# First version of a hand-synchronised four-engine kernel for two chained LoRA residual layers, with split float32r matmuls

A Trainium2 kernel in raw Bass, reviewed for correctness before it was run.

## The reference

~~~python
import numpy as np
import jax
import jax.numpy as jnp
def _softmax(x, axis=-1):
    return jax.nn.softmax(x, axis=axis)
def _gelu(x):
    return jax.nn.gelu(x, approximate=True)
def _silu(x):
    return jax.nn.silu(x)
def _sigmoid(x):
    return jax.nn.sigmoid(x)
def _layernorm(x, axis=-1, eps=1e-05):
    m = jnp.mean(x, axis=axis, keepdims=True)
    v = jnp.var(x, axis=axis, keepdims=True)
    return (x - m) / jnp.sqrt(v + eps)
def _scatter_add(tgt, idx, src, axis=0):
    return tgt.at[idx].add(src)
def _segment_sum(src, seg, n):
    return jax.ops.segment_sum(src, seg, n)
kernel_name = 'mk_cond_resid_d2_seqx_r2_b44e0b'
def setup_inputs(seed: int=0):
    np.random.seed(seed)
    _w = jnp.asarray
    def _rec_inputs():
        import jax
        import jax.numpy as jnp
        _rk = jax.random.key(seed)
        x = -0.000125 + 0.9999 * jax.random.normal(jax.random.fold_in(_rk, 1), (8, 512, 2048), jnp.float32)
        _lenS = 512 - jax.random.randint(jax.random.fold_in(_rk, 7), (8,), 0, max(1, 512 // 4) + 1, jnp.int32)
        _lenS2 = 512 - jax.random.randint(jax.random.fold_in(_rk, 8), (8,), 0, max(1, 512 // 4) + 1, jnp.int32)
        itok_B_3_7 = jax.random.randint(jax.random.fold_in(_rk, 11), (8,), 3, 8, jnp.int32)
        itok_B_0_15 = jax.random.randint(jax.random.fold_in(_rk, 12), (8,), 0, 16, jnp.int32)
        return (x, itok_B_3_7, itok_B_0_15)
    x, itok_B_3_7, itok_B_0_15 = _rec_inputs()
    def _L0_cond_setup():
        import jax, jax.numpy as jnp
        import numpy as np
        RANK = 16
        ALPHA = 16.0
        SCALING = ALPHA / RANK
        N_ADAPTERS = 8
        IN_F = 2048
        OUT_F = 2048
        BATCH = 4
        SEQ = 1024
        key = jax.random.key(seed)
        kx, ka, kb, ki = jax.random.split(key, 4)
        x = jax.random.normal(kx, (BATCH, SEQ, IN_F), dtype=jnp.float32)
        A = jax.random.normal(ka, (N_ADAPTERS, OUT_F, RANK), dtype=jnp.float32) * 0.02
        B = jax.random.normal(kb, (N_ADAPTERS, RANK, IN_F), dtype=jnp.float32) * 0.02
        adapter_ids = jax.random.randint(ki, (BATCH,), 0, N_ADAPTERS, dtype=jnp.int32)
        return {'x': x, 'A': A, 'B': B, 'adapter_ids': adapter_ids}
    _L0_cond_all = _L0_cond_setup()
    _L0_cond_in = {k: v for k, v in _L0_cond_all.items() if k in ('A', 'B')}
    del _L0_cond_all
    def _L1_cond_setup():
        import jax, jax.numpy as jnp
        import numpy as np
        SCALING = 16.0 / 16
        key = jax.random.key(seed)
        k1, k2, k3, k4, k5 = jax.random.split(key, 5)
        B, S, D_IN, D_OUT, R, N_ADPT = (8, 1024, 2048, 2048, 16, 16)
        x = jax.random.normal(k1, (B, S, D_IN), dtype=jnp.float32)
        adapter_indices = jax.random.randint(k2, (B,), 0, N_ADPT, dtype=jnp.int32)
        W = jax.random.normal(k3, (D_IN, D_OUT), dtype=jnp.float32) * 0.02
        lora_A = jax.random.normal(k4, (N_ADPT, D_IN, R), dtype=jnp.float32) * 0.02
        lora_B = jax.random.normal(k5, (N_ADPT, R, D_OUT), dtype=jnp.float32) * 0.02
        return {'x': x, 'adapter_indices': adapter_indices, 'W': W, 'lora_A': lora_A, 'lora_B': lora_B}
    _L1_cond_all = _L1_cond_setup()
    _L1_cond_in = {k: v for k, v in _L1_cond_all.items() if k in ('W', 'lora_A', 'lora_B')}
    del _L1_cond_all
    return {'x': x, 'itok_B_3_7': itok_B_3_7, 'itok_B_0_15': itok_B_0_15, 'L0_cond_A': _L0_cond_in['A'], 'L0_cond_B': _L0_cond_in['B'], 'L1_cond_W': _L1_cond_in['W'], 'L1_cond_lora_A': _L1_cond_in['lora_A'], 'L1_cond_lora_B': _L1_cond_in['lora_B']}
def reference(x, itok_B_3_7, itok_B_0_15, L0_cond_A, L0_cond_B, L1_cond_W, L1_cond_lora_A, L1_cond_lora_B):
    import jax
    import jax.numpy as jnp
    def _L0_cond_ref(x, A, B, adapter_ids):
        import jax, jax.numpy as jnp
        import numpy as np
        RANK = 16
        ALPHA = 16.0
        SCALING = ALPHA / RANK
        N_ADAPTERS = 8
        IN_F = 2048
        OUT_F = 2048
        BATCH = 4
        SEQ = 1024
        B_sel = B[adapter_ids]
        A_sel = A[adapter_ids]
        Bx = jnp.einsum('bni,bri->bnr', x, B_sel)
        out = jnp.einsum('bnr,bor->bno', Bx, A_sel)
        return out * SCALING
    def _L1_cond_ref(x, adapter_indices, W, lora_A, lora_B):
        import jax, jax.numpy as jnp
        import numpy as np
        SCALING = 16.0 / 16
        base_out = jnp.einsum('bsi,io->bso', x, W)
        A = lora_A[adapter_indices]
        Bm = lora_B[adapter_indices]
        xr = jnp.einsum('bsi,bir->bsr', x, A)
        lora_out = jnp.einsum('bsr,bro->bso', xr, Bm)
        return base_out + lora_out * SCALING
    x = x + _L0_cond_ref(x, L0_cond_A, L0_cond_B, itok_B_3_7)
    x = x + _L1_cond_ref(x, itok_B_0_15, L1_cond_W, L1_cond_lora_A, L1_cond_lora_B)
    return x
_drawn_inputs = setup_inputs
def setup_inputs(seed=0):
    import zlib
    import numpy as np
    out = dict(_drawn_inputs(seed))
    spreads = {}
    factors = {}
    for name, (base, spread) in spreads.items():
        noise = np.random.default_rng([zlib.crc32(name.encode()), seed]).standard_normal(out[name].shape)
        drawn = base * np.exp(spread * noise) if base else spread * noise
        out[name] = jnp.asarray(drawn.astype(out[name].dtype))
    for name, factor in factors.items():
        out[name] = (out[name] * factor).astype(out[name].dtype)
    return out
~~~

## The kernel

A first version; none has passed the check yet.

The kernel computes h = x + A·(B·x) and then y = h + h·W + lora(h) for eight batches, with features on partitions and the adapters picked by indices loaded at run time. Every fp32 operand is split into a rounded float32r high part and a low remainder, so that fast matmuls keep close to fp32 accuracy. The low-rank factors are stacked in four 32-row bands, so one matmul forms all four cross products. While TensorE runs the main product of batch b, the other engines prepare h for batch b+1 through double buffers ordered by counting semaphores.

~~~python
from contextlib import ExitStack
import concourse.bass as bass
from concourse import mybir
F32 = mybir.dt.float32
F32R = mybir.dt.float32r
I32 = mybir.dt.int32
ALU = mybir.AluOpType
P = 128
def lora_residual_program(nc, xT, ids0, ids1, A0, B0, W, A1, B1, yT):
    NB = ids0.shape[1]
    NA0, R, D = A0.shape
    NA1 = B1.shape[0]
    C = D // P
    N = xT.shape[3]
    HALF = C // 2
    REP = P // R
    BANDS = 4
    BAND = P // BANDS
    LEAD = 5
    with ExitStack() as ctx:
        def sb(name, shape, dt=F32):
            return ctx.enter_context(nc.sbuf_tensor(name, shape, dt))
        def pb(name, shape):
            return ctx.enter_context(nc.psum_tensor(name, shape, F32))
        def sem(name):
            return ctx.enter_context(nc.semaphore(name))
        h_hi = [sb(f"h_hi{i}", [P, C, N], F32R) for i in range(2)]
        h_lo = [sb(f"h_lo{i}", [P, C, N], F32R) for i in range(2)]
        w_raw = [sb(f"w_raw{i}", [P, C + 1, P]) for i in range(2)]
        w_hi = [sb(f"w_hi{i}", [P, C + 1, P], F32R) for i in range(2)]
        w_lo = [sb(f"w_lo{i}", [P, C, P], F32R) for i in range(2)]
        xh = [sb(f"xh{i}", [P, 2, N]) for i in range(2)]
        b_raw = sb("b_raw", [P, C, R])
        a1_raw = sb("a1_raw", [P, C, R])
        b_stk = [sb(f"b_stk{i}", [P, 2, BANDS, 2, R], F32R) for i in range(2)]
        a1_stk = [sb(f"a1_stk{i}", [P, 2, BANDS, 2, R], F32R) for i in range(2)]
        a_raw = [sb(f"a_raw{i}", [P, 2 * P]) for i in range(2)]
        a_stk = [sb(f"a_stk{i}", [P, 2 * P], F32R) for i in range(2)]
        bx_stk = sb("bx_stk", [P, N], F32R)
        xr_stk = sb("xr_stk", [P, N], F32R)
        y_out = [sb(f"y_out{i}", [P, N]) for i in range(2)]
        ids = sb("ids", [1, 2, NB], I32)
        y_ps = [pb(f"y_ps{i}", [P, N]) for i in range(2)]
        hd_ps = pb("hd_ps", [P, 2, N])
        bx_ps = pb("bx_ps", [P, N])
        xr_ps = pb("xr_ps", [P, N])
        ids_loaded = sem("ids_loaded")
        w_loaded = [sem(f"w_loaded{i}") for i in range(2)]
        x_loaded = [sem(f"x_loaded{i}") for i in range(2)]
        a_loaded = [sem(f"a_loaded{i}") for i in range(2)]
        b_loaded = sem("b_loaded")
        a1_loaded = sem("a1_loaded")
        y_stored = [sem(f"y_stored{i}") for i in range(2)]
        w_hi_done = sem("w_hi_done")
        w_lo_done = sem("w_lo_done")
        main_done = sem("main_done")
        y_hi_added = sem("y_hi_added")
        y_done = sem("y_done")
        b_hi_done = sem("b_hi_done")
        x_hi_done = sem("x_hi_done")
        a_hi_done = sem("a_hi_done")
        a_lo_done = sem("a_lo_done")
        a1_hi_done = sem("a1_hi_done")
        x_joined = sem("x_joined")
        hd_done = sem("hd_done")
        h_added = sem("h_added")
        h_hi_done = sem("h_hi_done")
        lo_done = sem("lo_done")
        prep_mm_done = sem("prep_mm_done")
        bx_hi_done = sem("bx_hi_done")
        bx_lo_done = sem("bx_lo_done")
        xr_hi_done = sem("xr_hi_done")
        xr_lo_done = sem("xr_lo_done")
        bx_zeroed = sem("bx_zeroed")
        xr_zeroed = sem("xr_zeroed")
        block = ctx.enter_context(nc.Block())
        def two(chunk):
            return bass.ds(chunk, 2)
        @block.sync
        def _(sp):
            sp.dma_start(ids[:, 0, :], ids0).then_inc(ids_loaded, 16)
            sp.dma_start(ids[:, 1, :], ids1).then_inc(ids_loaded, 16)
            sp.wait_ge(ids_loaded, 32)
            def id0(b):
                return sp.value_load(ids[0:1, 0, bass.ds(b, 1)], min_val=0, max_val=NA0 - 1)
            def id1(b):
                return sp.value_load(ids[0:1, 1, bass.ds(b, 1)], min_val=0, max_val=NA1 - 1)
            def rows_rep(dst, src):
                return dst, src.unsqueeze(0).broadcast_to([REP, R, src.shape[-1]])
            def load_w(b, j, u, a1, first=False):
                if not first:
                    sp.wait_ge(w_lo_done, b * C + j - 1)
                sp.dma_start(w_raw[u][:, 0:C, :], W[bass.ds(j, 1), :, :, :].rearrange("a p c n -> (a p) c n")
                             ).then_inc(w_loaded[u], 16)
                dst, src = rows_rep(w_raw[u][:, C, :], B1[bass.ds(a1, 1), :, bass.ds(j * P, P)]
                                    .rearrange("a r n -> (a r) n"))
                sp.dma_start(dst, src).then_inc(w_loaded[u], 16)
            def load_x(bp, j, u, first=False):
                if not first:
                    sp.wait_ge(lo_done, bp * C + j - 1)
                sp.dma_start(xh[u][:, :, :], xT[bass.ds(bp * HALF + j, 1), :, :, :]
                             .rearrange("a p c n -> (a p) c n")).then_inc(x_loaded[u], 16)
            def load_a(bp, k, u, a0, first=False):
                if not first:
                    sp.wait_ge(a_lo_done, bp * HALF + k - 1)
                dst, src = rows_rep(a_raw[u][:, :], A0[bass.ds(a0, 1), :, bass.ds(k * 2 * P, 2 * P)]
                                    .rearrange("a r n -> (a r) n"))
                sp.dma_start(dst, src).then_inc(a_loaded[u], 16)
            def load_b(bp, a0, first=False):
                if not first:
                    sp.wait_ge(lo_done, bp * C - HALF)
                sp.dma_start(b_raw[:, :, :], B0[bass.ds(a0, 1), :, :, :].rearrange("a p c r -> (a p) c r")
                             ).then_inc(b_loaded, 16)
            def load_a1(bp, a1, first=False):
                if not first:
                    sp.wait_ge(lo_done, bp * C)
                sp.dma_start(a1_raw[:, :, :], A1[bass.ds(a1, 1), :, :, :].rearrange("a p c r -> (a p) c r")
                             ).then_inc(a1_loaded, 16)
            def store_y(s, u):
                sp.wait_ge(y_done, s + 1)
                sp.dma_start(yT[bass.ds(s, 1), :, :].rearrange("a p n -> (a p) n"), y_out[u][:, :]
                             ).then_inc(y_stored[u], 16)
            a0, a1 = id0(0), id1(0)
            load_b(0, a0, first=True)
            for u in range(2):
                load_x(0, u, u, first=True)
            load_a1(0, a1, first=True)
            for u in range(2):
                load_a(0, u, u, a0, first=True)
            for u in range(2):
                load_w(0, u, u, a1, first=True)
            with sp.Fori(1, HALF // 2) as jj:
                for u in range(2):
                    load_x(0, 2 * jj + u, u)
            with sp.Fori(1, HALF // 2) as kk:
                for u in range(2):
                    load_a(0, 2 * kk + u, u, a0)
            def batch(b, prep=True, first=False):
                a1_now = id1(b)
                if prep:
                    a0, a1 = id0(b + 1), id1(b + 1)
                    load_b(b + 1, a0)
                def slot(jj, u, kind):
                    j = 2 * jj + u
                    if not (first and isinstance(j, int) and j < 2):
                        load_w(b, j, u, a1_now)
                    if kind == "x":
                        load_x(b + 1, j, u)
                    elif kind == "h":
                        load_a(b + 1, j - HALF, u, a0)
                    if not (first and isinstance(j, int) and j < 3):
                        store_y(b * C + j - 3, 1 - u)
                ahead = 2 if first else 0
                for jj in range(ahead):
                    for u in range(2):
                        slot(jj, u, "x")
                if prep:
                    with sp.Fori(ahead, HALF // 2) as jj:
                        for u in range(2):
                            slot(jj, u, "x")
                    load_a1(b + 1, a1)
                    with sp.Fori(HALF // 2, HALF) as jj:
                        for u in range(2):
                            slot(jj, u, "h")
                else:
                    with sp.Fori(0, HALF) as jj:
                        for u in range(2):
                            slot(jj, u, None)
            batch(0, first=True)
            with sp.Fori(1, NB - 1) as b:
                batch(b)
            batch(NB - 1, prep=False)
            for s in range(NB * C - 3, NB * C):
                store_y(s, s % 2)
            for u in range(2):
                sp.wait_ge(y_stored[u], 16 * (NB * C // 2))
        @block.scalar
        def _(act):
            def split_w(s, u, first=False):
                act.wait_ge(w_loaded[u], (s - u) * 16 + 32)
                if not first:
                    act.wait_ge(main_done, s - 1)
                act.copy(w_hi[u][:, :, :], w_raw[u][:, :, :]).then_inc(w_hi_done, 1)
            def split_cols(stk, raw, k, u, done):
                act.copy(stk[u][:, :, :, 0, :],
                         raw[:, two(k), :].unsqueeze(2).broadcast_to([P, 2, BANDS, R])).then_inc(done, 1)
            def x_step(bp, par, j, u, first=False):
                q = bp * C + j
                act.wait_ge(b_loaded, bp * 16 + 16)
                if not first:
                    act.wait_ge(prep_mm_done, q - 1)
                split_cols(b_stk, b_raw, 2 * j, u, b_hi_done)
                act.wait_ge(x_loaded[u], (bp * HALF + j - u) * 8 + 16)
                act.copy(h_hi[par][:, two(2 * j), :], xh[u][:, :, :]).then_inc(x_hi_done, 1)
            def bx_split(bp):
                act.wait_ge(prep_mm_done, bp * C + HALF)
                act.copy(bx_stk[:, :], bx_ps[:, :]).then_inc(bx_hi_done, 1)
            def h_step(bp, par, j, u):
                q, k = bp * C + j, j - HALF
                act.wait_ge(a_loaded[u], (bp * HALF + k - u) * 8 + 16)
                act.wait_ge(prep_mm_done, q - 1)
                act.copy(a_stk[u][:, :], a_raw[u][:, :]).then_inc(a_hi_done, 1)
                act.wait_ge(a1_loaded, bp * 16 + 16)
                split_cols(a1_stk, a1_raw, 2 * k, u, a1_hi_done)
                act.wait_ge(h_added, bp * HALF + k + 1)
                act.copy(h_hi[par][:, two(2 * k), :], xh[u][:, :, :]).then_inc(h_hi_done, 1)
            def xr_split(b):
                act.wait_ge(prep_mm_done, b * C + C)
                act.wait_ge(main_done, b * C)
                act.copy(xr_stk[:, :], xr_ps[:, :]).then_inc(xr_hi_done, 1)
            for u in range(2):
                x_step(0, 0, u, u, first=True)
            split_w(0, 0, first=True)
            with act.Fori(1, HALF // 2) as jj:
                for u in range(2):
                    x_step(0, 0, 2 * jj + u, u)
            bx_split(0)
            with act.Fori(HALF // 2, HALF) as jj:
                for u in range(2):
                    h_step(0, 0, 2 * jj + u, u)
            def batch(b, par, prep=True):
                xr_split(b)
                if prep:
                    act.wait_ge(y_done, b * C)
                    with act.Fori(0, HALF // 2) as jj:
                        for u in range(2):
                            j = 2 * jj + u
                            split_w(b * C + j + 1, 1 - u)
                            x_step(b + 1, 1 - par, j, u)
                    bx_split(b + 1)
                    with act.Fori(HALF // 2, HALF) as jj:
                        for u in range(2):
                            j = 2 * jj + u
                            split_w(b * C + j + 1, 1 - u)
                            h_step(b + 1, 1 - par, j, u)
                else:
                    split_w(b * C + 1, 1)
                    with act.Fori(1, HALF) as jj:
                        for u in range(2):
                            split_w(b * C + 2 * jj + u, u)
            with act.Fori(0, NB // 2 - 1) as pair:
                for par in range(2):
                    batch(2 * pair + par, par)
            batch(NB - 2, 0)
            batch(NB - 1, 1, prep=False)
        @block.vector
        def _(dve):
            def split_w(s, u):
                dve.wait_ge(w_hi_done, s + 1)
                dve.tensor_tensor(w_hi[u][P // 2:P, C, :], w_raw[u][P // 2:P, C, :],
                                  w_hi[u][P // 2:P, C, :].bitcast(F32), ALU.subtract)
                dve.tensor_tensor(w_lo[u][:, :, :], w_raw[u][:, 0:C, :],
                                  w_hi[u][:, 0:C, :].bitcast(F32), ALU.subtract).then_inc(w_lo_done, 1)
            def split_cols(stk, raw, k, u):
                dve.tensor_tensor(stk[u][:, :, :, 1, :],
                                  raw[:, two(k), :].unsqueeze(2).broadcast_to([P, 2, BANDS, R]),
                                  stk[u][:, :, :, 0, :].bitcast(F32), ALU.subtract)
            def split_bands(b, stk, ps, done, zeroed):
                for band in (1, 3):
                    rows = slice(band * BAND, (band + 1) * BAND)
                    last = dve.tensor_tensor(stk[rows, :], ps[rows, :], stk[rows, :].bitcast(F32), ALU.subtract)
                last.then_inc(done, 1)
                dve.wait_ge(done, b + 1)
                dve.memset(ps[:, :], 0.0).then_inc(zeroed, 1)
            def x_step(bp, par, j, u):
                dve.wait_ge(b_hi_done, bp * HALF + j + 1)
                split_cols(b_stk, b_raw, 2 * j, u)
                dve.wait_ge(x_hi_done, bp * HALF + j + 1)
                dve.tensor_tensor(h_lo[par][:, two(2 * j), :], xh[u][:, :, :],
                                  h_hi[par][:, two(2 * j), :].bitcast(F32), ALU.subtract).then_inc(lo_done, 1)
            def bx_split(bp):
                dve.wait_ge(bx_hi_done, bp + 1)
                split_bands(bp, bx_stk, bx_ps, bx_lo_done, bx_zeroed)
            def h_step(bp, par, j, u):
                k = j - HALF
                n = bp * HALF + k
                dve.wait_ge(lo_done, bp * C + HALF)
                dve.tensor_tensor(xh[u][:, :, :], h_hi[par][:, two(2 * k), :].bitcast(F32),
                                  h_lo[par][:, two(2 * k), :].bitcast(F32), ALU.add).then_inc(x_joined, 1)
                dve.wait_ge(a_hi_done, n + 1)
                dve.tensor_tensor(a_stk[u][P // 2:P, :], a_raw[u][P // 2:P, :],
                                  a_stk[u][P // 2:P, :].bitcast(F32), ALU.subtract).then_inc(a_lo_done, 1)
                dve.wait_ge(a1_hi_done, n + 1)
                split_cols(a1_stk, a1_raw, 2 * k, u)
                dve.wait_ge(x_joined, n + 1)
                dve.wait_ge(hd_done, n + 1)
                dve.tensor_tensor(xh[u][:, :, :], hd_ps[:, :, :], xh[u][:, :, :], ALU.add).then_inc(h_added, 1)
                dve.wait_ge(h_hi_done, n + 1)
                dve.tensor_tensor(h_lo[par][:, two(2 * k), :], xh[u][:, :, :],
                                  h_hi[par][:, two(2 * k), :].bitcast(F32), ALU.subtract).then_inc(lo_done, 1)
            def xr_split(b):
                dve.wait_ge(xr_hi_done, b + 1)
                split_bands(b, xr_stk, xr_ps, xr_lo_done, xr_zeroed)
            def finish_y(b, par, j, u):
                s = b * C + j
                dve.wait_ge(main_done, s + 1)
                dve.wait_ge(y_stored[u], (s - u) * 8)
                one = bass.ds(j, 1)
                dve.tensor_tensor(y_out[u][:, :], y_ps[u][:, :],
                                  h_hi[par][:, one, :].rearrange("p a n -> p (a n)").bitcast(F32),
                                  ALU.add).then_inc(y_hi_added, 1)
                dve.wait_ge(y_hi_added, s + 1)
                dve.tensor_tensor(y_out[u][:, :], y_out[u][:, :],
                                  h_lo[par][:, one, :].rearrange("p a n -> p (a n)").bitcast(F32),
                                  ALU.add).then_inc(y_done, 1)
            dve.memset(bx_ps[:, :], 0.0).then_inc(bx_zeroed, 1)
            dve.memset(xr_ps[:, :], 0.0).then_inc(xr_zeroed, 1)
            for u in range(2):
                x_step(0, 0, u, u)
            split_w(0, 0)
            with dve.Fori(1, HALF // 2) as jj:
                for u in range(2):
                    x_step(0, 0, 2 * jj + u, u)
            bx_split(0)
            with dve.Fori(HALF // 2, HALF) as jj:
                for u in range(2):
                    h_step(0, 0, 2 * jj + u, u)
            def batch(b, par, prep=True):
                xr_split(b)
                if prep:
                    with dve.Fori(0, HALF // 2) as jj:
                        for u in range(2):
                            j = 2 * jj + u
                            split_w(b * C + j + 1, 1 - u)
                            x_step(b + 1, 1 - par, j, u)
                            finish_y(b, par, j, u)
                    bx_split(b + 1)
                    with dve.Fori(HALF // 2, HALF) as jj:
                        for u in range(2):
                            j = 2 * jj + u
                            split_w(b * C + j + 1, 1 - u)
                            h_step(b + 1, 1 - par, j, u)
                            finish_y(b, par, j, u)
                else:
                    with dve.Fori(0, HALF - 1) as jj:
                        for u in range(2):
                            j = 2 * jj + u
                            split_w(b * C + j + 1, 1 - u)
                            finish_y(b, par, j, u)
                    split_w(b * C + C - 1, 1)
                    for j in range(C - 2, C):
                        finish_y(b, par, j, j % 2)
            with dve.Fori(0, NB // 2 - 1) as pair:
                for par in range(2):
                    batch(2 * pair + par, par)
            batch(NB - 2, 0)
            batch(NB - 1, 1, prep=False)
        @block.tensor
        def _(pe):
            def bx_chunks(bp, par, j, u):
                pe.wait_ge(bx_zeroed, bp + 1)
                pe.wait_ge(lo_done, bp * C + j + 1)
                accumulate(bx_ps, b_stk, par, 2 * j, u)
            def xr_chunks(bp, par, j, u):
                pe.wait_ge(xr_zeroed, bp + 1)
                pe.wait_ge(lo_done, bp * C + j + 1)
                accumulate(xr_ps, a1_stk, par, 2 * (j - HALF), u)
            def accumulate(ps, stk, par, c0, u):
                for c in range(2):
                    cols = stk[u][:, c, :, :, :].rearrange("p a b r -> p (a b r)")
                    for h in (h_hi[par], h_lo[par]):
                        last = pe.matmul(ps[:, :], cols,
                                         h[:, bass.ds(c0 + c, 1), :].rearrange("p a n -> p (a n)"),
                                         start=False, stop=False, skip_group_check=True)
                last.then_inc(prep_mm_done, 1)
            def h_delta(bp, j, u):
                n = bp * HALF + j - HALF
                pe.wait_ge(bx_lo_done, bp + 1)
                pe.wait_ge(a_lo_done, n + 1)
                pe.wait_ge(h_added, n)
                for c in range(2):
                    last = pe.matmul(hd_ps[:, c, :], a_stk[u][:, c * P:(c + 1) * P], bx_stk[:, :],
                                     start=True, stop=True)
                last.then_inc(hd_done, 1)
            def main(b, par, j, u, chunks):
                for c in chunks:
                    if c == 0:
                        pe.wait_ge(w_lo_done, b * C + j + 1)
                    for w, h in ((w_hi, h_hi), (w_hi, h_lo), (w_lo, h_hi)):
                        pe.matmul(y_ps[u][:, :], w[u][:, c, :], h[par][:, c, :],
                                  start=(c == 0 and w is w_hi and h is h_hi), stop=False)
            def low_rank_out(b, u):
                pe.wait_ge(xr_lo_done, b + 1)
                pe.matmul(y_ps[u][:, :], w_hi[u][:, C, :], xr_stk[:, :], start=False, stop=True
                          ).then_inc(main_done, 1)
            def batch(b, par, prep=True):
                if prep:
                    for jj0, jj1, kind in ((0, HALF // 2, "x"), (HALF // 2, HALF, "h")):
                        with pe.Fori(jj0, jj1) as jj:
                            for u in range(2):
                                j = 2 * jj + u
                                if kind == "x":
                                    main(b, par, j, u, range(C))
                                    low_rank_out(b, u)
                                    bx_chunks(b + 1, 1 - par, j, u)
                                else:
                                    main(b, par, j, u, range(LEAD))
                                    h_delta(b + 1, j, u)
                                    main(b, par, j, u, range(LEAD, C))
                                    low_rank_out(b, u)
                                    xr_chunks(b + 1, 1 - par, j, u)
                else:
                    with pe.Fori(0, HALF) as jj:
                        for u in range(2):
                            main(b, par, 2 * jj + u, u, range(C))
                            low_rank_out(b, u)
            with pe.Fori(0, HALF // 2) as jj:
                for u in range(2):
                    bx_chunks(0, 0, 2 * jj + u, u)
            with pe.Fori(HALF // 2, HALF) as jj:
                for u in range(2):
                    h_delta(0, 2 * jj + u, u)
                    xr_chunks(0, 0, 2 * jj + u, u)
            with pe.Fori(0, NB // 2 - 1) as pair:
                for par in range(2):
                    batch(2 * pair + par, par)
            batch(NB - 2, 0)
            batch(NB - 1, 1, prep=False)
_INS = ["xT", "ids0", "ids1", "A0", "B0", "W", "A1", "B1"]
def kernel(x, itok_B_3_7, itok_B_0_15, L0_cond_A, L0_cond_B, L1_cond_W, L1_cond_lora_A, L1_cond_lora_B):
    import numpy as np
    import concourse.bacc as bacc
    from concourse.bass_utils import run_bass_kernel_spmd
    nb, n, d = x.shape
    c = d // P
    a0, b0, w, a1, b1 = (np.asarray(v) for v in (L0_cond_A, L0_cond_B, L1_cond_W, L1_cond_lora_A,
                                                 L1_cond_lora_B))
    r = a0.shape[2]
    laid = {
        "xT": np.asarray(x).transpose(0, 2, 1).reshape(nb, c // 2, 2, P, n).transpose(0, 1, 3, 2, 4)
                           .reshape(nb * c // 2, P, 2, n),
        "ids0": np.asarray(itok_B_3_7).reshape(1, nb),
        "ids1": np.asarray(itok_B_0_15).reshape(1, nb),
        "A0": a0.transpose(0, 2, 1),
        "B0": b0.reshape(-1, r, c, P).transpose(0, 3, 2, 1),
        "W": w.reshape(c, P, c, P).transpose(2, 1, 0, 3),
        "A1": a1.reshape(-1, c, P, r).transpose(0, 2, 1, 3),
        "B1": b1,
    }
    nc = bacc.Bacc("TRN2", target_bir_lowering=False, num_devices=1)
    arrays, args = {}, []
    for name in _INS:
        a = np.ascontiguousarray(laid[name])
        arrays[f"in_{name}"] = a
        args.append(nc.dram_tensor(f"in_{name}", a.shape, mybir.dt.from_np(a.dtype), kind="ExternalInput").ap())
    out = nc.dram_tensor("out_y", (nb * c, P, n), F32, kind="ExternalOutput").ap()
    lora_residual_program(nc, *args, out)
    got = run_bass_kernel_spmd(nc, [arrays], core_ids=[0]).results[0]["out_y"]
    return np.ascontiguousarray(got.reshape(nb, d, n).transpose(0, 2, 1))
~~~

## The check

The check is the build for the chip, then a run in the instruction-level simulator with its race detector on. The run must end, and the outputs must be finite and agree with the reference within bounds. The ways it can end:

A. it passes
B. a data race: two accesses to the same memory (SBUF, PSUM or DRAM) that nothing orders, a PSUM bank conflict among them
C. a semaphore race: a wait that different increments can meet, or an increment or clear that is not ordered with a wait and can change what the wait sees
D. deadlock or hang: instructions wait on each other for ever, whether the build finds the cycle, the simulator stops, or the run times out
E. NaN or inf turns up in an output or on the way
F. wrong values: finite, but they differ from the reference by more than the check allows
G. a read of memory that was never written or still holds another tile's data, or an access out of bounds
H. the build refuses the kernel: no space, an operand or instruction that the hardware rules do not allow, or a check of the builder such as low-precision accumulation
I. the chip stops the program with an error

## The review, before the run

Sizes: NB=8, C=16, HALF=8, N=512, R=16.

**Space.** h_hi and h_lo take 131072 bytes per partition and the W buffers 51200. The remaining tensors bring the total to 208960. The Trainium skill's page "SBUF — State Buffer" gives about 208 KiB (212992) usable, so roughly 4 KB is spare. PSUM uses six of eight banks, and no two tensors share a bank.

**y_ps[u] reuse.** `main` for step s waits only for `w_lo_done >= s+1`, with no direct wait on the DVE read of step s-2. DVE issues `split_w(s)` after `finish_y(s-2)`, whose PSUM read was closed by `wait_ge(y_hi_added, …)`. The order holds, also at batch boundaries and in the tail.

**w_raw, w_hi, w_lo.** The load of s waits for `b * C + j - 1`, so the split of s-2 is finished. ACT waits for `main_done >= s-1`, so PE has left the slot. `w_loaded[u]` receives 32 per step and the wait `(s - u) * 16 + 32` counts both DMAs.

**xh.** `load_x(bp, j)` waits for `lo_done >= bp*C+j-1`, which covers step q-2 whether that was an x step or an h step. The in-place add waits for x_joined and hd_done. `h_lo` is rewritten only after h_hi_done.

**h_hi/h_lo across batches.** `act.wait_ge(y_done, b * C)` closes batch b-1 before the same-parity buffers are refilled. DVE inherits this through x_hi_done. Within a batch, h overwrites x only after hd_done, which follows bx_lo_done and so every bx matmul. `main(b, 0)` needs the last h chunk, and `xr_chunks(b, 15)` has already waited for it on PE.

**bx_ps, xr_ps.** They are zeroed by DVE, and every matmul uses `start=False`. The Trainium skill's page "PSUM — Partial Sum Buffer" allows this on trn2, because overwriting and adding to zero agree. The zeroed counts are 1 at the start plus 1 per split, so batch bp finds bp+1. The memset waits for the DVE subtracts, and those follow the ACT copy.

**Stacks.** `b_stk`, `a_stk` and `a1_stk` are rewritten after `prep_mm_done >= q-1`, which covers q-2. `h_delta` precedes `xr_chunks` on PE, so a_stk is covered too. `bx_stk` and `xr_stk` wait for the last PE reader. `hd_ps` is guarded by `h_added >= n`.

**DMA semaphores.** Each slot has one load group in flight. `y_stored[u]` is awaited at `(s - u) * 8`, which is 16 per earlier store, and the final wait is 16·64.

**Deadlock.** SP slot j needs DVE trip j-2 for `load_x` and `load_a`, and trip j-3 for the store. DVE trip j-1 needs loads no later than slot j. At a boundary, `load_w(b, 0)` needs only `w_lo_done >= bC-1`. ACT signals `xr_hi_done` before it waits for y_done. `h_delta` sits after five chunks of a step whose weights are already split. No cycle was found, and prologue and tail counts match.

**Values.** Row p of a_stk holds rank p%16, and bx rows are band·32+half·16+r. Bands 0 and 1 carry A high and bands 2 and 3 A low; bands 0 and 2 carry bx high and bands 1 and 3 bx low. All four products appear once. The host layouts of W, A1, B0 and xT match their slices. Every byte read has been written.

**Operand rules.** Paired SBUF inputs start on the same partition (0 or 64). No DVE op takes two PSUM inputs. `split_cols` uses three free dims. DMAs move plain float32, or int32 for `ids`, without a cast.

**Least trusted place.** `rows_rep` gives a [128, n] destination and an [8, 16, n] broadcast source. Element counts and order agree, and the destination's partitions stay in dim 0, as the Trainium skill's page "DMA: Bandwidth & Descriptors" requires. A builder that insists on equal shapes would refuse it. The second doubt is that single increments stand for earlier unmarked ops of the same engine, which in-order completion supports.

Chances: A 66%, B 7%, C 2%, D 4%, E 1%, F 6%, G 2%, H 11%, I 1%.

Forecast: A

## The result

The version passed the check.

## Why

No earlier try and no run with a part left out is shown. The pass shows that the whole scheme holds in the simulator. The reasons below come from reading the code, and each slip named is not run.

**`y_ps[u]`, written by PE and read by DVE.** PE has no direct wait on the read of step s-2. It waits for `pe.wait_ge(w_lo_done, b * C + j + 1)`, that is, for DVE's `split_w(s)`. DVE issues `split_w(s)` in trip s-1, after `finish_y(s-2)` in the trip before. The PSUM add inside `finish_y` has been completed by `dve.wait_ge(y_hi_added, s + 1)`. Splitting weights one step further ahead on DVE would put `split_w(s)` before that read. In batches with `prep`, PE's `lo_done` wait in `bx_chunks` or `xr_chunks` of step s-1 would still come after the read, because DVE raises it in trip s-1. If only the last batch, which has no such chunks, were split that far ahead, nothing else would hold PE back from its third step on.

**DVE's order inside an "h" trip.** PE runs `main(b, par, j, u, range(LEAD))`, then `h_delta`, then the other chunks and `low_rank_out`, which raises `main_done`. DVE runs `split_w`, `h_step`, `finish_y`. If `finish_y` stood before `h_step`, DVE would wait for `main_done` of step j. PE would stand earlier, at `pe.wait_ge(a_lo_done, n + 1)`, which only the later `h_step` can meet. At b=0, j=8 the prologue has raised `a_lo_done` to 8 and the wait asks for 9, so both would stop.

**`h_hi` and `h_lo`, reused across batches.** The buffers being filled for batch b+1 last served batch b-1. `act.wait_ge(y_done, b * C)` covers every step of b-1, and each `y_done` follows that step's `main_done`, so both PE's and DVE's reads are finished. DVE's writes of `h_lo` follow through `x_hi_done`. The wait may be stronger than needed: ACT's waits on `main_done` in `xr_split` and `split_w` also stand before each refill, and through `w_lo_done` they follow earlier `finish_y` reads. A version without it is not run.

**x replaced by h in the same buffer.** ACT overwrites a chunk only after `act.wait_ge(h_added, …)`. Behind that stand `hd_done`, `bx_lo_done`, `bx_hi_done` and `prep_mm_done >= bp * C + HALF`. Every matmul of B·x has therefore finished reading x.

**`bx_ps` and `xr_ps`.** All their matmuls carry `start=False`. The zero comes from `dve.memset(ps[:, :], 0.0).then_inc(zeroed, 1)`, issued after `dve.wait_ge(done, b + 1)`. One increment at the start plus one per batch meets `pe.wait_ge(bx_zeroed, bp + 1)`. With the increment kept but the memset left out, one batch's sum would run into the next.

**DMA counts.** A W step adds 32 to `w_loaded[u]` and comes every second step. The wait `(s - u) * 16 + 32` is therefore the full total and cannot be met by part of a transfer. `load_w` waits for `b * C + j - 1`, so step s-2 has been split before its slot is refilled.

**Bands.** Rows 64 to 127 of `a_stk` and of the B1 slot hold the low parts, and bands 1 and 3 of `bx_stk` and `xr_stk` hold the low parts of the product. All four cross products therefore appear once. Splitting bands 2 and 3 instead would leave out two products and count others wrongly.

**`rows_rep`.** The destination has shape [128, n] and the source [8, 16, n]. The pass shows that the builder accepts this pair and that the order is right.

The evidence does not settle which waits are spare, how much accuracy margin remains, or what dropping the `w_lo`·`h_lo` product costs. It says only that the result is within bounds.

## On a chip

Nothing shown compares the chip's rounding to float32r with the simulator's. By the code, DVE subtracts the very value that `act.copy` produced, so a different rounding would move the split point, while the rounding of the low parts and the dropped `w_lo`·`h_lo` product would still contribute error. Running time on the chip is equally open, since no timing is shown.

## The review in hindsight

The forecast was right. No single step decides a pass; the one on `y_ps[u]` held: it saw that PE has no direct wait on the DVE read and found the order in DVE's program, with `split_w(s)` after `finish_y(s-2)`, closed by `y_hi_added`. The chain for x replaced by h was followed equally far, back to the last B·x matmul.

The place named as least trusted, `rows_rep`, was a fair doubt. No line shown says whether unequal shapes are accepted, and the pass answered it.

Two gaps remain. The deadlock paragraph says that "`h_delta` sits after five chunks of a step whose weights are already split", but it does not state the other half: on DVE, `h_step` must stand before `finish_y` in that trip. The code has that order, so the conclusion stands, though the argument was incomplete. The values paragraph checks the four products of the low-rank stacks but says nothing of the main product, where `main` forms three and leaves out `w_lo`·`h_lo`.

## What to carry to other kernels

Where a buffer has no wait of its own between reader and next writer, look for another semaphore that the reading engine raises later in its program and that the writer waits on, and check that the read is finished by then at every loop boundary and in the tail. When one engine's step is cut in two by work for the next batch, write out the order on both engines, because swapping two calls in one of them can close a cycle. For counted DMA semaphores whose slot is refilled only after its wait has passed, check that each wait equals the sum of all increments issued so far on that slot.
